# Pacing of the GpSimd embedding gathers with short filler memsets on a scratch row

A Trainium2 kernel in raw Bass, reviewed for correctness before it was run.

## The reference

~~~python
import numpy as np
import jax
import jax.numpy as jnp
def _softmax(x, axis=-1):
    return jax.nn.softmax(x, axis=axis)
def _gelu(x):
    return jax.nn.gelu(x, approximate=True)
def _silu(x):
    return jax.nn.silu(x)
def _sigmoid(x):
    return jax.nn.sigmoid(x)
def _layernorm(x, axis=-1, eps=1e-05):
    m = jnp.mean(x, axis=axis, keepdims=True)
    v = jnp.var(x, axis=axis, keepdims=True)
    return (x - m) / jnp.sqrt(v + eps)
def _scatter_add(tgt, idx, src, axis=0):
    return tgt.at[idx].add(src)
def _segment_sum(src, seg, n):
    return jax.ops.segment_sum(src, seg, n)
kernel_name = 'mk_dlrm_tower_d1_rec_r8_d1bef4'
def setup_inputs(seed: int=0):
    np.random.seed(seed)
    _w = jnp.asarray
    def _rec_inputs():
        import jax
        import jax.numpy as jnp
        _tk = jax.random.key(seed)
        dense_ctx = jax.random.normal(jax.random.fold_in(_tk, 190), (2048, 16), jnp.float32)
        ids = jnp.stack([jax.random.randint(jax.random.fold_in(_tk, 200 + f), (2048,), 0, v, jnp.int32) for f, v in enumerate([1250, 1250, 125000, 125000, 1000, 1250, 1250, 1000, 1250, 1000, 1250, 12500, 1250, 12500, 1250, 125000, 1250, 1250, 1250, 1000, 125000, 12500, 125000, 12500, 1000, 1250])], axis=1)
        tbl_0 = 0.05 * jax.random.normal(jax.random.fold_in(_tk, 500 + 0), (1250, 32), jnp.float32)
        tbl_1 = 0.05 * jax.random.normal(jax.random.fold_in(_tk, 500 + 1), (1250, 32), jnp.float32)
        tbl_2 = 0.05 * jax.random.normal(jax.random.fold_in(_tk, 500 + 2), (125000, 32), jnp.float32)
        tbl_3 = 0.05 * jax.random.normal(jax.random.fold_in(_tk, 500 + 3), (125000, 32), jnp.float32)
        tbl_4 = 0.05 * jax.random.normal(jax.random.fold_in(_tk, 500 + 4), (1000, 32), jnp.float32)
        tbl_5 = 0.05 * jax.random.normal(jax.random.fold_in(_tk, 500 + 5), (1250, 32), jnp.float32)
        tbl_6 = 0.05 * jax.random.normal(jax.random.fold_in(_tk, 500 + 6), (1250, 32), jnp.float32)
        tbl_7 = 0.05 * jax.random.normal(jax.random.fold_in(_tk, 500 + 7), (1000, 32), jnp.float32)
        tbl_8 = 0.05 * jax.random.normal(jax.random.fold_in(_tk, 500 + 8), (1250, 32), jnp.float32)
        tbl_9 = 0.05 * jax.random.normal(jax.random.fold_in(_tk, 500 + 9), (1000, 32), jnp.float32)
        tbl_10 = 0.05 * jax.random.normal(jax.random.fold_in(_tk, 500 + 10), (1250, 32), jnp.float32)
        tbl_11 = 0.05 * jax.random.normal(jax.random.fold_in(_tk, 500 + 11), (12500, 32), jnp.float32)
        tbl_12 = 0.05 * jax.random.normal(jax.random.fold_in(_tk, 500 + 12), (1250, 32), jnp.float32)
        tbl_13 = 0.05 * jax.random.normal(jax.random.fold_in(_tk, 500 + 13), (12500, 32), jnp.float32)
        tbl_14 = 0.05 * jax.random.normal(jax.random.fold_in(_tk, 500 + 14), (1250, 32), jnp.float32)
        tbl_15 = 0.05 * jax.random.normal(jax.random.fold_in(_tk, 500 + 15), (125000, 32), jnp.float32)
        tbl_16 = 0.05 * jax.random.normal(jax.random.fold_in(_tk, 500 + 16), (1250, 32), jnp.float32)
        tbl_17 = 0.05 * jax.random.normal(jax.random.fold_in(_tk, 500 + 17), (1250, 32), jnp.float32)
        tbl_18 = 0.05 * jax.random.normal(jax.random.fold_in(_tk, 500 + 18), (1250, 32), jnp.float32)
        tbl_19 = 0.05 * jax.random.normal(jax.random.fold_in(_tk, 500 + 19), (1000, 32), jnp.float32)
        tbl_20 = 0.05 * jax.random.normal(jax.random.fold_in(_tk, 500 + 20), (125000, 32), jnp.float32)
        tbl_21 = 0.05 * jax.random.normal(jax.random.fold_in(_tk, 500 + 21), (12500, 32), jnp.float32)
        tbl_22 = 0.05 * jax.random.normal(jax.random.fold_in(_tk, 500 + 22), (125000, 32), jnp.float32)
        tbl_23 = 0.05 * jax.random.normal(jax.random.fold_in(_tk, 500 + 23), (12500, 32), jnp.float32)
        tbl_24 = 0.05 * jax.random.normal(jax.random.fold_in(_tk, 500 + 24), (1000, 32), jnp.float32)
        tbl_25 = 0.05 * jax.random.normal(jax.random.fold_in(_tk, 500 + 25), (1250, 32), jnp.float32)
        _rk = jax.random.fold_in(_tk, 7)
        W_top1 = 0.0606339 * jax.random.normal(jax.random.fold_in(_tk, 801), (272, 512), jnp.float32)
        W_top2 = 0.0441942 * jax.random.normal(jax.random.fold_in(_tk, 802), (512, 256), jnp.float32)
        W_top3 = 0.0625 * jax.random.normal(jax.random.fold_in(_tk, 803), (256, 1), jnp.float32)
        b_top1 = jnp.zeros((512,), jnp.float32)
        b_top2 = jnp.zeros((256,), jnp.float32)
        return (dense_ctx, ids, tbl_0, tbl_1, tbl_2, tbl_3, tbl_4, tbl_5, tbl_6, tbl_7, tbl_8, tbl_9, tbl_10, tbl_11, tbl_12, tbl_13, tbl_14, tbl_15, tbl_16, tbl_17, tbl_18, tbl_19, tbl_20, tbl_21, tbl_22, tbl_23, tbl_24, tbl_25, W_top1, b_top1, W_top2, b_top2, W_top3)
    dense_ctx, ids, tbl_0, tbl_1, tbl_2, tbl_3, tbl_4, tbl_5, tbl_6, tbl_7, tbl_8, tbl_9, tbl_10, tbl_11, tbl_12, tbl_13, tbl_14, tbl_15, tbl_16, tbl_17, tbl_18, tbl_19, tbl_20, tbl_21, tbl_22, tbl_23, tbl_24, tbl_25, W_top1, b_top1, W_top2, b_top2, W_top3 = _rec_inputs()
    def _L0_rec_setup():
        import jax, jax.numpy as jnp
        import numpy as np
        M_FIELDS = 26
        H1 = 128
        H2 = 128
        BATCH = 256
        EMB_K = 32
        def _cin_layer(x_prev, x0, W, b):
            return jnp.einsum('bik,bjk,hij->bhk', x_prev, x0, W) + b[None, :, None]
        key = jax.random.key(seed)
        k0, k1, k2, k3, k4 = jax.random.split(key, 5)
        inputs = jax.random.normal(k0, (BATCH, M_FIELDS, EMB_K), dtype=jnp.float32)
        W1 = jax.random.normal(k1, (H1, M_FIELDS, M_FIELDS), dtype=jnp.float32) * 0.05
        b1 = jax.random.normal(k2, (H1,), dtype=jnp.float32) * 0.05
        W2 = jax.random.normal(k3, (H2, H1, M_FIELDS), dtype=jnp.float32) * 0.05
        b2 = jax.random.normal(k4, (H2,), dtype=jnp.float32) * 0.05
        return {'inputs': inputs, 'W1': W1, 'b1': b1, 'W2': W2, 'b2': b2}
    _L0_rec_all = _L0_rec_setup()
    _L0_rec_in = {k: v for k, v in _L0_rec_all.items() if k in ('W1', 'b1', 'W2', 'b2')}
    del _L0_rec_all
    return {'dense_ctx': dense_ctx, 'ids': ids, 'tbl_0': tbl_0, 'tbl_1': tbl_1, 'tbl_2': tbl_2, 'tbl_3': tbl_3, 'tbl_4': tbl_4, 'tbl_5': tbl_5, 'tbl_6': tbl_6, 'tbl_7': tbl_7, 'tbl_8': tbl_8, 'tbl_9': tbl_9, 'tbl_10': tbl_10, 'tbl_11': tbl_11, 'tbl_12': tbl_12, 'tbl_13': tbl_13, 'tbl_14': tbl_14, 'tbl_15': tbl_15, 'tbl_16': tbl_16, 'tbl_17': tbl_17, 'tbl_18': tbl_18, 'tbl_19': tbl_19, 'tbl_20': tbl_20, 'tbl_21': tbl_21, 'tbl_22': tbl_22, 'tbl_23': tbl_23, 'tbl_24': tbl_24, 'tbl_25': tbl_25, 'W_top1': W_top1, 'b_top1': b_top1, 'W_top2': W_top2, 'b_top2': b_top2, 'W_top3': W_top3, 'L0_rec_W1': _L0_rec_in['W1'], 'L0_rec_b1': _L0_rec_in['b1'], 'L0_rec_W2': _L0_rec_in['W2'], 'L0_rec_b2': _L0_rec_in['b2']}
def reference(dense_ctx, ids, tbl_0, tbl_1, tbl_2, tbl_3, tbl_4, tbl_5, tbl_6, tbl_7, tbl_8, tbl_9, tbl_10, tbl_11, tbl_12, tbl_13, tbl_14, tbl_15, tbl_16, tbl_17, tbl_18, tbl_19, tbl_20, tbl_21, tbl_22, tbl_23, tbl_24, tbl_25, W_top1, b_top1, W_top2, b_top2, W_top3, L0_rec_W1, L0_rec_b1, L0_rec_W2, L0_rec_b2):
    import jax
    import jax.numpy as jnp
    def _L0_rec_ref(inputs, W1, b1, W2, b2):
        import jax, jax.numpy as jnp
        import numpy as np
        M_FIELDS = 26
        H1 = 128
        H2 = 128
        BATCH = 256
        EMB_K = 32
        def _cin_layer(x_prev, x0, W, b):
            return jnp.einsum('bik,bjk,hij->bhk', x_prev, x0, W) + b[None, :, None]
        x1 = _cin_layer(inputs, inputs, W1, b1)
        x2 = _cin_layer(x1, inputs, W2, b2)
        res = jnp.concatenate([x1, x2], axis=1)
        return jnp.sum(res, axis=-1)
    e = jnp.stack([tbl_0[ids[:, 0]], tbl_1[ids[:, 1]], tbl_2[ids[:, 2]], tbl_3[ids[:, 3]], tbl_4[ids[:, 4]], tbl_5[ids[:, 5]], tbl_6[ids[:, 6]], tbl_7[ids[:, 7]], tbl_8[ids[:, 8]], tbl_9[ids[:, 9]], tbl_10[ids[:, 10]], tbl_11[ids[:, 11]], tbl_12[ids[:, 12]], tbl_13[ids[:, 13]], tbl_14[ids[:, 14]], tbl_15[ids[:, 15]], tbl_16[ids[:, 16]], tbl_17[ids[:, 17]], tbl_18[ids[:, 18]], tbl_19[ids[:, 19]], tbl_20[ids[:, 20]], tbl_21[ids[:, 21]], tbl_22[ids[:, 22]], tbl_23[ids[:, 23]], tbl_24[ids[:, 24]], tbl_25[ids[:, 25]]], axis=1)
    z = _L0_rec_ref(e, L0_rec_W1, L0_rec_b1, L0_rec_W2, L0_rec_b2)
    z = z.reshape(z.shape[0], -1)
    h = jnp.concatenate([z, dense_ctx], axis=1)
    h = jnp.maximum(h @ W_top1 + b_top1, 0.0)
    h = jnp.maximum(h @ W_top2 + b_top2, 0.0)
    y = h @ W_top3
    return y
_drawn_inputs = setup_inputs
def setup_inputs(seed=0):
    import zlib
    import numpy as np
    out = dict(_drawn_inputs(seed))
    spreads = {'b_top1': (0.0, 2.0), 'b_top2': (0.0, 0.8)}
    factors = {'tbl_0': 8.0,
     'tbl_1': 8.0,
     'tbl_2': 8.0,
     'tbl_3': 8.0,
     'tbl_4': 8.0,
     'tbl_5': 8.0,
     'tbl_6': 8.0,
     'tbl_7': 8.0,
     'tbl_8': 8.0,
     'tbl_9': 8.0,
     'tbl_10': 8.0,
     'tbl_11': 8.0,
     'tbl_12': 8.0,
     'tbl_13': 8.0,
     'tbl_14': 8.0,
     'tbl_15': 8.0,
     'tbl_16': 8.0,
     'tbl_17': 8.0,
     'tbl_18': 8.0,
     'tbl_19': 8.0,
     'tbl_20': 8.0,
     'tbl_21': 7.662,
     'tbl_22': 8.0,
     'tbl_23': 8.0,
     'tbl_24': 8.0,
     'tbl_25': 8.0,
     'L0_rec_W1': 8.0,
     'L0_rec_W2': 4.091,
     'dense_ctx': 5.559}
    for name, (base, spread) in spreads.items():
        noise = np.random.default_rng([zlib.crc32(name.encode()), seed]).standard_normal(out[name].shape)
        drawn = base * np.exp(spread * noise) if base else spread * noise
        out[name] = jnp.asarray(drawn.astype(out[name].dtype))
    for name, factor in factors.items():
        out[name] = (out[name] * factor).astype(out[name].dtype)
    return out
~~~

## The kernel before

This version passed the check below.

Parts that the change does not touch are left out, as marked.

~~~python
from contextlib import ExitStack
import concourse.bass as bass
from concourse import mybir
fp32 = mybir.dt.float32
int32 = mybir.dt.int32
bf16 = mybir.dt.bfloat16
fp32r = mybir.dt.float32r
ALU = mybir.AluOpType
ACT = mybir.ActivationFunctionType
NP = 128
B, F, K = 2048, 26, 32
H = 128
ND = 16
N1, N2 = 512, 256
TILES = B // NP
Q = NP // K
GROUPS = NP // Q
HALF = GROUPS // 2
UNIT = 2
UNITS = GROUPS // UNIT
BANK = 512
HF = F // 2
def tri(r):
    return r * (r + 1) // 2
NPAIR = tri(HF)
CONST = NPAIR
FIELD0 = 96
ROWS = FIELD0 + HF
ONE = F
TS = F + 1
LOW = 64
UPPER = CONST + 1 - LOW
SMALL = 7
TALL = 10
P28, N28 = 0, HF - 1
NU_LAST, MU_SMALL, MU_TALL = 0, 1, 1 + SMALL
P1, N1S = P28 + N28, 4
CROSS = [(0, 4), (4, 7), (7, 10), (10, 13)]
ONE_UPPER = [(1, 3), (2, 3)]
NPACK = P1 + N1S
KP = 96 + UPPER
V_ONE, V_P1 = 0, 1
V_OTHER = V_P1 + N1S
V_OWN = V_OTHER + HF
V_P28 = V_OWN + HF - SMALL
NV = V_P28 + N28
PARTS = 3
SHORTS = 10
PER_BANK = 5
MARK_UNITS = (1, 4, 6, 8, 10, 12, 14, 15)
MARK_TERMS = (6, 12, 18, 24, 30)
def short_fields(rows):
    return sorted(range(F), key=lambda f: rows[f])[:SHORTS]
def build(nc, dense_ctx, ids, short_ids, tables, W_top1, b_top1, W_top2, b_top2, W_top3, W1, b1, W2, b2, out):
    ctx = ExitStack()
    with ctx:
        def sb(name, shape, dt=fp32):
            return ctx.enter_context(nc.sbuf_tensor(name, shape, dt))
        def sem(name):
            return ctx.enter_context(nc.semaphore(name))
        SHORT = short_fields([table.shape[0] for table in tables])
        short_rows_of = [tables[f].shape[0] for f in SHORT]
        SIZES = sorted(set(short_rows_of))
        CHUNK = max(n for n in range(1, NP + 1) if all(size % n == 0 for size in SIZES))
        CHUNKS = [size // CHUNK for size in SIZES]
        OF_SIZE = [[o for o in range(SHORTS) if short_rows_of[o] == size] for size in SIZES]
        FIRST_CHUNK = [sum(rows // CHUNK for rows in short_rows_of[:o]) for o in range(SHORTS + 1)]
        ALL_CHUNKS = FIRST_CHUNK[SHORTS]
        assert all(short_rows_of[o] <= short_rows_of[o + 1] for o in range(SHORTS - 1))
        BY_CHUNK = [min(o for o in range(SHORTS) if short_rows_of[o] > c * CHUNK) for c in range(CHUNKS[-1])]
        ONEHOT_AT = [sum(SHORTS - BY_CHUNK[d] for d in range(c)) for c in range(CHUNKS[-1] + 1)]
        BY_FIELD = sorted(SHORT)
        ROW_PARTS = [BY_FIELD[j:j + PER_BANK] for j in range(0, SHORTS, PER_BANK)]
        idx = sb("idx", [NP, TILES * F], int32)
        emb = [sb(f"emb{n}", [NP, F * K]) for n in range(2)]
        embT = [sb(f"embT{n}", [NP, GROUPS, F]) for n in range(2)]
        diag = sb("diag", [NP, GROUPS, Q, F + 1])
        PAIRS_SIZE, PACK_SIZE = 2 * HALF * 2 * ROWS, NPACK * NP
        work = sb("work", [NP, PAIRS_SIZE + PACK_SIZE])
        pairs = work[:, 0:PAIRS_SIZE].rearrange("p (n g c x) -> p n g c x", n=2, g=HALF, c=2)
        packs = work[:, PAIRS_SIZE:PAIRS_SIZE + PACK_SIZE].rearrange("p (s b) -> p s b", s=NPACK)
        t_area = sb("t_area", [NP, 2 * 2 * TS * NP])
        tsum = t_area[:, :].rearrange("p (n s b) -> p n s b", n=2, s=2 * TS)
        v = sb("v", [NP, NV, H])
        ident = sb("ident", [NP, NP])
        top1_hi, top1_lo = (sb(f"top1_{part}", [NP, 2, N1], fp32r) for part in ("hi", "lo"))
        top1d = sb("top1d", [3 * K, N1 + N2], fp32r)
        top2_hi, top2_lo = (sb(f"top2_{part}", [NP, N1 // NP, N2], fp32r) for part in ("hi", "lo"))
        top3 = sb("top3", [NP, N2])
        b2k = sb("b2k", [NP, 1])
        denseT = sb("denseT", [3 * K, B], fp32r)
        z_hi, z_lo = (sb(f"z_{part}", [NP, 2, 2, NP], fp32r) for part in ("hi", "lo"))
        h1_hi, h1_lo = (sb(f"h1_{part}", [NP, N1], fp32r) for part in ("hi", "lo"))
        y = sb("y", [NP, TILES])
        zero = sb("zero", [NP, 1])
        table_parts = sb("table_parts", [CHUNK, ALL_CHUNKS, PARTS, K], bf16)
        ids_all = sb("ids_all", [CHUNK, SHORTS, NP], int32)
        ids_left = sb("ids_left", [CHUNK, SHORTS, NP], bf16)
        onehot_area = sb("onehot", [NP, ALL_CHUNKS * NP], bf16)
        onehot = onehot_area[0:CHUNK, :].rearrange("p (j b) -> p j b", b=NP)
        first_row_int, first_row = sb("first_row_int", [NP, len(SIZES)], int32), sb("first_row", [NP, len(SIZES)])
        T_SIZE = 2 * TS * NP
        cut = [0, 0]
        def part_of_tsum(n, size):
            cut[n] += size
            assert cut[n] <= T_SIZE
            return t_area[:, n * T_SIZE + cut[n] - size:n * T_SIZE + cut[n]]
        w2raw = part_of_tsum(0, H * F).rearrange("p (i m) -> p i m", m=F)
        w1raw = part_of_tsum(0, F * F).rearrange("p (r c) -> p r c", c=F)
        MOVED = HF * F * HF
        moved = [area[:, 0:MOVED].rearrange("p (x y z) -> p x y z", x=HF, y=F) for area in (work, t_area)]
        assert MOVED <= PAIRS_SIZE and MOVED <= T_SIZE
        w2T = part_of_tsum(1, F * H).rearrange("p (m h) -> p m h", h=H)
        w1p = part_of_tsum(1, 2 * (NPAIR + 1)).rearrange("p (c x) -> p c x", c=2)
        w1s = [part_of_tsum(1, F * HF).rearrange("p (y z) -> p y z", y=F) for c in range(2)]
        onehot_words = onehot_area[:, :].bitcast(fp32)
        chunks_of = [len(of) * chunks for of, chunks in zip(OF_SIZE, CHUNKS)]
        table_at = [F * NPAIR + sum(chunks_of[:size]) * K for size in range(len(SIZES) + 1)]
        raw_tables = [onehot_words[0:CHUNK, lo:hi].rearrange("p (c k) -> p c k", k=K) for lo, hi in zip(table_at, table_at[1:])]
        assert len(SIZES) == 2 and table_at[-1] <= ALL_CHUNKS * NP // 2
        extra = [onehot_words[:, 0:F * NPAIR].rearrange("p (y x) -> p y x", y=F),
                 part_of_tsum(1, F * NPAIR).rearrange("p (y x) -> p y x", y=F)]
        dense_raw = part_of_tsum(1, TILES * ND).rearrange("p (t c) -> p t c", c=ND)
        dense = v[:, 0:TILES * 3 * K // H, :].rearrange("p s h -> p (s h)").rearrange("p (t c) -> p t c", c=3 * K)
        TOP_AT = TILES * 3 * K // H
        top_raw = v[0:3 * K, TOP_AT:TOP_AT + (N1 + N2) // H, :].rearrange("p s h -> p (s h)")
        assert TOP_AT + (N1 + N2) // H <= V_OWN
        top1_raw, top2_raw = (packs[:, 8 * n:8 * n + 8, :].rearrange("p s b -> p (s b)").rearrange("p (a x) -> p a x", a=a)
                              for n, a in enumerate((2, N1 // NP)))
        last_packs = work[:, 0:PACK_SIZE].rearrange("p (s b) -> p s b", s=NPACK)
        assert PACK_SIZE <= PAIRS_SIZE // 2
        last_h1_hi, last_h1_lo = (part[:, :, :, :].rearrange("p a n b -> p (a n b)") for part in (z_hi, z_lo))
        psum = ctx.enter_context(nc.psum_tensor("psum", [NP, 8, BANK], fp32))
        T_BANKS = 3
        z_ps = psum[:, 3, :]
        def h2_ps(t):
            return psum[:, 7 if isinstance(t, int) and t == TILES - 1 else 6, 0:N2]
        h1_ps = psum[:, 4:6, :].rearrange("p c (a n b) -> p (c a) n b", n=2, b=NP)
        def h1_parts(t):
            if isinstance(t, int) and t == TILES - 1:
                return last_h1_hi, last_h1_lo
            return h1_hi[:, :], h1_lo[:, :]
        def rows_ps(part):
            return psum[:, 7 - part, 0:PER_BANK * PARTS * K]
        w1_in, w2_in, b1_in, b2_in = sem("w1_in"), sem("w2_in"), sem("b1_in"), sem("b2_in")
        dense_in, top_in, top3_in = sem("dense_in"), sem("top_in"), sem("top3_in")
        idx_in = sem("idx_in")
        gathered = [[sem(f"gathered{n}_{c}") for c in range(2)] for n in range(2)]
        short_in = [sem(f"short_in{n}") for n in range(2)]
        ids_in = sem("ids_in")
        rows_known = sem("rows_known")
        left_ready = sem("left_ready")
        onehot_ready = sem("onehot_ready")
        rows_full, rows_ready = sem("rows_full"), sem("rows_ready")
        ident_zero, ident_ready = sem("ident_zero"), sem("ident_ready")
        zero_ready, diag_zero = sem("zero_ready"), sem("diag_zero")
        v_zero = sem("v_zero")
        top_zero = sem("top_zero")
        dense_ready = sem("dense_ready")
        dve_own = sem("dve_own")
        sym_ready = sem("sym_ready")
        prep_full = sem("prep_full")
        prep_out = sem("prep_out")
        extra_ready = sem("extra_ready")
        consts_ready = sem("consts_ready")
        embT_ready, diag_ready = sem("embT_ready"), sem("diag_ready")
        pairs_ready = sem("pairs_ready")
        pieces_out, packs_ready = sem("pieces_out"), sem("packs_ready")
        last_packs_zero = sem("last_packs_zero")
        t_full, t_out = sem("t_full"), sem("t_out")
        progress = sem("progress")
        z_full, z_out = sem("z_full"), sem("z_out")
        h1_full, h1_out = sem("h1_full"), sem("h1_out")
        top1_in, top1_ready = sem("top1_in"), sem("top1_ready")
        top2_in, top2_ready = sem("top2_in"), sem("top2_ready")
        z_lo_ready, h1_lo_ready = sem("z_lo_ready"), sem("h1_lo_ready")
        h2_full, y_ready = sem("h2_full"), sem("y_ready")
        stored = sem("stored")
        def rows_in(i, n, c):
            later = sum(f // HF == c for f in range(F) if f not in SHORT)
            return 16 * (later * i + (HF if n == 0 else later))
        w2T_jobs = [range(m, min(m + 4, F)) for m in range(0, F, 4)]
        v_jobs = [([("one", c, 0, CONST + 1 - c) for c in range(2)],
                   [(c, 1, 0, LOW, LOW * c, V_ONE) for c in range(2)]
                   + [(c, 1, LOW, CONST + 1 - c, 32 * ONE_UPPER[c][0], V_P1 + ONE_UPPER[c][1]) for c in range(2)])]
        for j, (lo, hi) in enumerate(CROSS):
            v_jobs.append(([("cross", 0, nu, HF) for nu in range(lo, hi)], [(0, hi - lo, 0, HF, 32 * j, V_P1)]))
        JOBS_W1 = len(v_jobs)
        for c in range(2):
            for lo in range(0, HF, 4):
                hi = min(lo + 4, HF)
                at = (32 * 2 * c, V_P28 + lo) if lo < N28 else (32 * (2 * c + 1), V_P28 + NU_LAST)
                v_jobs.append(([("other", c, nu, CONST + 1) for nu in range(lo, hi)],
                               [(0, hi - lo, 0, LOW, LOW * c, V_OTHER + lo), (0, hi - lo, LOW, CONST + 1, *at)]))
            for lo in range(0, HF, 4):
                moves = []
                for mu in range(lo, min(lo + 4, HF)):
                    rows = tri(mu + 1)
                    if mu < SMALL:
                        moves.append((mu - lo, 1, 0, rows, 32 * (2 * c + 1), V_P28 + MU_SMALL + mu))
                        continue
                    moves.append((mu - lo, 1, 0, min(rows, LOW), LOW * c, V_OWN + mu - SMALL))
                    if mu >= TALL:
                        moves.append((mu - lo, 1, LOW, rows, 32 * (2 * c + 1), V_P28 + MU_TALL + mu - TALL))
                v_jobs.append(([("own", c, mu, tri(mu + 1)) for mu in range(lo, min(lo + 4, HF))], moves))
        DENSE_JOBS = TILES * NP // BANK
        AFTER_W2T = DENSE_JOBS + len(w2T_jobs)
        AFTER_MOVED = AFTER_W2T + F
        AFTER_V0 = AFTER_MOVED + (JOBS_W1 + len(v_jobs)) // 2
        AFTER_V1 = AFTER_V0 + (len(v_jobs) - JOBS_W1) // 4
        PREPS = AFTER_MOVED + len(v_jobs)
        def prep_bank(n):
            return psum[:, 4 + n % 4, :]
        def marks_in(t):
            rows, layer, cross = t + 1 >= 1, t >= 3, t != 1
            return len(MARK_UNITS) + 2 * rows + layer + len(MARK_TERMS) * cross
        block = ctx.enter_context(nc.Block())
        @block.sync
        def _(eng):
            def load_ids_all(t):
                src = short_ids[:, bass.ts(t, NP)].rearrange("(o j) b -> o j b", o=1)
                eng.dma_start(ids_all[:, :, :], src.broadcast_to([CHUNK, SHORTS, NP])).then_inc(ids_in, 16)
            by_quadrant = ids.rearrange("(g q t) f -> q g (t f)", g=GROUPS, q=Q)
            for q in range(Q):
                eng.dma_start(idx[K * q:K * q + K, :], by_quadrant[q]).then_inc(idx_in, 16)
            eng.dma_start(dense_raw.rearrange("p t c -> p (t c)"), dense_ctx.rearrange("(p t) c -> p (t c)", p=NP))\
                .then_inc(dense_in, 16)
            eng.dma_start(w1raw.rearrange("p r c -> p (r c)"), W1.rearrange("h r c -> h (r c)")).then_inc(w1_in, 16)
            eng.dma_start(w2raw.rearrange("p i m -> p (i m)"), W2.rearrange("h i m -> h (i m)")).then_inc(w2_in, 16)
            eng.wait_ge(top_zero, 1)
            for at in (0, K, 2 * K):
                eng.dma_start(top_raw[at:at + ND, 0:N1], W_top1[2 * H:2 * H + ND, :]).then_inc(top_in, 16)
                eng.dma_start(top_raw[at + ND:at + ND + 1, N1:N1 + N2], b_top2.rearrange("(o n) -> o n", o=1)).then_inc(top_in, 16)
                eng.dma_start(top_raw[at + ND:at + ND + 1, 0:N1], b_top1.rearrange("(o n) -> o n", o=1)).then_inc(top_in, 16)
            for c in range(2):
                eng.dma_start(w1p[:, c, NPAIR:NPAIR + 1], b1.rearrange("(h o) -> h o", o=1)).then_inc(b1_in, 16)
            eng.dma_start(b2k[:, :], b2.rearrange("(h o) -> h o", o=1)).then_inc(b2_in, 16)
            for size, of in enumerate(OF_SIZE):
                for j, o in enumerate(of):
                    n = CHUNKS[size]
                    eng.dma_start(raw_tables[size][:, j * n:(j + 1) * n, :].rearrange("p c k -> p (c k)"),
                                  tables[SHORT[o]].rearrange("(p c) k -> p (c k)", c=n)).then_inc(short_in[size], 16)
            eng.dma_start(top1_raw, W_top1[0:2 * H, :].rearrange("(a p) n -> p a n", p=NP)).then_inc(top1_in, 16)
            eng.dma_start(top2_raw, W_top2.rearrange("(a p) n -> p a n", p=NP)).then_inc(top2_in, 16)
            load_ids_all(1)
            eng.dma_start(top3[:, :], W_top3.rearrange("n o -> o n").broadcast_to([NP, N2])).then_inc(top3_in, 16)
            for t in range(2, TILES):
                eng.wait_ge(left_ready, t - 1)
                load_ids_all(t)
            eng.wait_ge(y_ready, TILES)
            eng.dma_start(out.rearrange("(p t) o -> p (t o)", p=NP), y[:, :]).then_inc(stored, 16)
            eng.wait_ge(stored, 16)
        LOADS_TOP = 9
        @block.gpsimd
        def _(eng):
            eng.memset(ident[:, :], 0.0).then_inc(ident_zero, 1)
            eng.wait_ge(ident_zero, 1)
            eng.affine_select(out=ident[:, :], in_=ident[:, :], compare_op=ALU.not_equal, fill=1.0, base=0,
                              pattern=[[-1, NP]], channel_multiplier=1).then_inc(ident_ready, 1)
            for size, n in enumerate(CHUNKS):
                eng.iota(first_row_int[:, size:size + 1], pattern=[[0, 1]], base=0, channel_multiplier=n).then_inc(rows_known, 1)
            def gather(t, paced_by, marks):
                n = t % 2
                fields = [f for f in range(F) if f not in SHORT or isinstance(t, int) and t == 0]
                for j, f in enumerate(fields):
                    mark = marks(j)
                    if mark > 0 and (j == 0 or mark > marks(j - 1)):
                        eng.wait_ge(paced_by, mark)
                        eng.nop(nofuse=True)
                    eng.indirect_dma_start(
                        emb[n][:, f * K:(f + 1) * K], None, tables[f],
                        bass.IndirectOffsetOnAxis(ap=idx[:, t * F + f:t * F + f + 1], axis=0),
                    ).then_inc(gathered[n][f // HF], 16)
            eng.wait_ge(idx_in, 16 * Q)
            eng.nop(nofuse=True)
            gather(0, prep_full, lambda j: 0)
            gather(1, prep_full, lambda j: AFTER_W2T + HF + 2 * j)
            done = 0
            for t in range(2, TILES):
                eng.wait_ge(embT_ready, 2 * (t - 1))
                marked = marks_in(t - 2)
                gather(t, progress, lambda j: done + min(j + 1, marked))
                done += marked
            eng.wait_ge(t_full, UNITS * (TILES - 1) + UNITS // 2)
            eng.memset(last_packs[:, :, :], 0.0).then_inc(last_packs_zero, 1)
        @block.vector
        def _(eng):
            own = 0
            nc.vector.memset(zero[:, :], 0.0).then_inc(zero_ready, 1)
            nc.vector.memset(top_raw[:, :], 0.0).then_inc(top_zero, 1)
            nc.vector.memset(dense, 1.0).then_inc(dve_own, 1)
            own += 1
            eng.wait_ge(dve_own, own)
            whole = dense[:, :, 2 * K:3 * K]
            eng.wait_ge(dense_in, 16)
            nc.vector.tensor_copy(dense[:, :, 2 * K:2 * K + ND], dense_raw).then_inc(dve_own, 1)
            own += 1
            eng.wait_ge(dve_own, own)
            nc.vector.tensor_copy(dense[:, :, 0:K].bitcast(fp32r), whole)
            nc.vector.tensor_copy(dense[:, :, K:2 * K].bitcast(fp32r), whole).then_inc(dve_own, 1)
            own += 1
            eng.wait_ge(dve_own, own)
            nc.vector.tensor_tensor(whole, whole, dense[:, :, 0:K], ALU.subtract).then_inc(dense_ready, 1)
            eng.wait_ge(w1_in, 16)
            diagonal = w1raw.rearrange("p r c -> p (r c)")[:, 0:F * F:F + 1]
            nc.vector.tensor_scalar(diagonal, diagonal, 0.5, None, ALU.mult).then_inc(dve_own, 1)
            own += 1
            eng.wait_ge(dve_own, own)
            w1t = w1raw.rearrange("p r c -> p c r")
            for c in range(2):
                mine = slice(HF * c, HF * c + HF)
                for o in range(2):
                    rows = slice(HF * (c ^ o), HF * (c ^ o) + HF)
                    nc.vector.tensor_tensor(w1s[c][:, HF * o:HF * o + HF, :], w1raw[:, rows, mine],
                                            w1t[:, rows, mine], ALU.add)
                for r in range(HF):
                    rows, cols = HF * c + r, slice(HF * c, HF * c + r + 1)
                    last = nc.vector.tensor_tensor(w1p[:, c, tri(r):tri(r) + r + 1], w1raw[:, rows, cols],
                                                   w1t[:, rows, cols], ALU.add)
            last.then_inc(sym_ready, 1)
            eng.wait_ge(diag_zero, 1)
            for q in range(Q):
                part = slice(K * q, K * q + K)
                nc.vector.memset(diag[part, :, q, ONE], 1.0)
            def make_onehot(t):
                eng.wait_ge(ids_in, 16 * t)
                for size, of in enumerate(OF_SIZE):
                    mine = slice(of[0], of[-1] + 1)
                    last = nc.vector.tensor_scalar(ids_left[:, mine, :], ids_all[:, mine, :],
                                                   first_row[0:CHUNK, size:size + 1], None, ALU.subtract)
                last.then_inc(left_ready, 1)
                eng.wait_ge(left_ready, t)
                for c in range(CHUNKS[-1]):
                    last = nc.vector.tensor_scalar(onehot[:, ONEHOT_AT[c]:ONEHOT_AT[c + 1], :], ids_left[:, BY_CHUNK[c]:SHORTS, :],
                                                   float(c), None, ALU.is_equal)
                last.then_inc(onehot_ready, 1)
            def make_rows(t, n):
                for part, fields in enumerate(ROW_PARTS):
                    eng.wait_ge(rows_full, 2 * (t - 1) + part + 1)
                    of_field = rows_ps(part).rearrange("p (j a k) -> p j k a", a=PARTS, k=K)
                    runs = [j for j, f in enumerate(fields) if j == 0 or fields[j - 1] != f - 1] + [PER_BANK]
                    for lo, hi in zip(runs, runs[1:]):
                        last = nc.vector.tensor_reduce(
                            emb[n][:, fields[lo] * K:(fields[lo] + hi - lo) * K].rearrange("p (j k) -> p j k", k=K),
                            of_field[:, lo:hi], mybir.AxisListType.X, ALU.add)
                last.then_inc(rows_ready, 1)
            eng.wait_ge(rows_known, len(SIZES))
            nc.vector.tensor_copy(first_row[:, :], first_row_int[:, :])
            def split_tables(size, own):
                raw, of = raw_tables[size], OF_SIZE[size]
                eng.wait_ge(short_in[size], 16 * len(of))
                mine = slice(FIRST_CHUNK[of[0]], FIRST_CHUNK[of[-1] + 1])
                for part in range(PARTS):
                    nc.vector.tensor_copy(table_parts[:, mine, part, :], raw).then_inc(dve_own, 1)
                    own += 1
                    eng.wait_ge(dve_own, own)
                    if part + 1 < PARTS:
                        nc.vector.tensor_tensor(raw, raw, table_parts[:, mine, part, :], ALU.subtract).then_inc(dve_own, 1)
                        own += 1
                        eng.wait_ge(dve_own, own)
                return own
            eng.wait_ge(top_in, 16 * LOADS_TOP)
            nc.vector.tensor_copy(top1d[:, :], top_raw[:, :]).then_inc(dve_own, 1)
            own += 1
            eng.wait_ge(dve_own, own)
            nc.vector.tensor_tensor(top1d[K:2 * K, :], top_raw[K:2 * K, :], top1d[K:2 * K, :].bitcast(fp32), ALU.subtract)
            eng.wait_ge(prep_full, DENSE_JOBS)
            nc.vector.memset(v[:, V_P1:V_P1 + N1S, :], 0.0)
            eng.wait_ge(b2_in, 16)
            nc.vector.tensor_scalar(b2k[:, :], b2k[:, :], float(K), None, ALU.mult).then_inc(consts_ready, 1)
            own = split_tables(0, own)
            for c in range(2):
                eng.wait_ge(prep_out, AFTER_W2T + HF * (c + 1))
                for x in range(HF):
                    halves = moved[c][:, x, x:F, x]
                    last = nc.vector.tensor_scalar(halves, halves, 0.5, None, ALU.mult)
                last.then_inc(dve_own, 1)
                own += 1
                eng.wait_ge(dve_own, own)
                by_x = moved[c].rearrange("p x y z -> p y z x")
                for r in range(HF):
                    at = tri(r)
                    nc.vector.memset(extra[c][:, r, at + r:at + r + 1], 0.0)
                    last = nc.vector.tensor_tensor(extra[c][:, r + 1:F, at:at + r + 1], moved[c][:, r, r + 1:F, 0:r + 1],
                                                   by_x[:, r + 1:F, r, 0:r + 1], ALU.add)
                    if r:
                        last = nc.vector.tensor_copy(extra[c][:, r, at:at + r], by_x[:, r, r, 0:r])
                last.then_inc(extra_ready, 1)
            eng.wait_ge(extra_ready, 2)
            nc.vector.memset(pairs[:, :, :, 0, CONST:FIELD0], 1.0)
            nc.vector.memset(pairs[:, :, :, 1, CONST:ROWS], 1.0)
            eng.wait_ge(top1_in, 16)
            nc.vector.tensor_copy(top1_hi[:, :, :], top1_raw).then_inc(dve_own, 1)
            own += 1
            eng.wait_ge(dve_own, own)
            nc.vector.tensor_tensor(top1_lo[:, :, :], top1_raw, top1_hi[:, :, :].bitcast(fp32), ALU.subtract)\
                .then_inc(top1_ready, 1)
            eng.wait_ge(top2_in, 16)
            nc.vector.tensor_copy(top2_hi[:, :, :], top2_raw).then_inc(dve_own, 1)
            own += 1
            eng.wait_ge(dve_own, own)
            nc.vector.tensor_tensor(top2_lo[:, :, :], top2_raw, top2_hi[:, :, :].bitcast(fp32), ALU.subtract)\
                .then_inc(top2_ready, 1)
            eng.wait_ge(top1_ready, 1)
            eng.wait_ge(top2_ready, 1)
            nc.vector.memset(packs[:, :, :], 0.0).then_inc(dve_own, 1)
            own += 1
            eng.wait_ge(dve_own, own)
            def pack(t, n):
                into = packs
                if isinstance(t, int) and t == TILES - 1:
                    into = last_packs
                    eng.wait_ge(last_packs_zero, 1)
                elif not (isinstance(t, int) and t < 1):
                    eng.wait_ge(z_full, t)
                eng.wait_ge(t_out, UNITS * t + UNITS)
                for c in range(2):
                    first, second = 32 * 2 * c, 32 * (2 * c + 1)
                    own_at, other_at = c * TS + c * HF, c * TS + (1 - c) * HF
# ... lines 420 to 456 left out
            def transposes(t, i, n):
                e = embT[n][:, :, :]
                for c in range(2):
                    eng.wait_ge(gathered[n][c], rows_in(i, n, c))
                    if c == 0 and not (isinstance(t, int) and t < 2):
                        eng.wait_ge(diag_ready, 2 * t - 2)
                    nc.vector.transpose(e[:, :, c * HF:(c + 1) * HF].rearrange("p g m -> p m g"),
# ... lines 464 to 466 left out
            def make_pairs(t, n, between=None):
                e = embT[n][:, :, :]
                halves = e.rearrange("p g (c r) -> p g c r", c=2)
                for half in range(2):
                    if half == 1 and between is not None:
                        between()
                    if not (isinstance(t, int) and t < 1):
                        eng.wait_ge(t_full, UNITS * t - UNITS + (UNITS // 2) * (half + 1))
                    g = slice(HALF * half, HALF * half + HALF)
# ... lines 476 to 480 left out
            def tile(t, i, n):
                make_rows(t, n)
                eng.wait_ge(rows_ready, t)
                transposes(t, i, n)
                known = isinstance(t, int)
                make_pairs(t, n, (lambda: make_onehot(t + 1)) if not known or t + 1 < TILES else None)
                if not known or t >= 2:
                    z_low(t - 2, n)
                if not known or t >= 4:
                    make_y(t - 4)
                if not known or t >= 2:
                    pack(t - 1, 1 - n)
                if not known or t >= 3:
                    h1_low(t - 3, 1 - n)
            transposes(0, 0, 0)
# ... lines 496 to 519 left out
        def _(eng):
# ... lines 521 to 544 left out
            def fill_diag(t, n, half, quadrants=range(Q)):
                eng.wait_ge(embT_ready, 2 * t + 2)
                if not (isinstance(t, int) and t < 1):
                    eng.wait_ge(t_full, UNITS * t - UNITS + (UNITS // 2) * (half + 1))
                g = slice(HALF * half, HALF * half + HALF)
# ... lines 550 to 555 left out
            def unit_out(t, n, u):
                if u == 0 and isinstance(t, int) and t == 0:
                    eng.wait_ge(extra_ready, 2)
                if u == 0 and not (isinstance(t, int) and t < 2):
                    eng.wait_ge(z_full, t - 1)
                    eng.wait_ge(packs_ready, t - 1)
# ... lines 562 to 566 left out
            def z_move(t, i, n):
                if not (isinstance(i, int) and i < 1):
                    eng.wait_ge(h1_full, i)
                eng.wait_ge(z_full, t + 1)
                nc.scalar.copy(z_hi[:, 0, n, :], z_ps[:, 0:NP])
                nc.scalar.activation(z_hi[:, 1, n, :], z_ps[:, NP:2 * NP], ACT.Identity, bias=b2k[:, 0:1]).then_inc(z_out, 1)
            def h1_move(t, i, n):
                hi, _ = h1_parts(t)
                if isinstance(t, int) and t == TILES - 1:
                    eng.wait_ge(h1_lo_ready, t)
                elif not (isinstance(t, int) and t < 1):
                    eng.wait_ge(h2_full, t)
                eng.wait_ge(h1_full, i + 1)
                nc.scalar.activation(hi.rearrange("p (a b) -> p a b", b=NP), h1_ps[:, :, n, :],
                                     ACT.Relu).then_inc(h1_out, 1)
            def step(t, i, n):
                known = isinstance(t, int)
                if not known or t < TILES:
                    for u in range(UNITS // 2):
                        unit_out(t, n, u)
                if not known or 3 <= t < TILES:
                    h1_move(t - 3, i - 2 + n, 1 - n)
                if not known or t < TILES:
                    for u in range(UNITS // 2, UNITS):
                        unit_out(t, n, u)
                if known and t == 0:
                    v_out(AFTER_V1, PREPS)
                if not known or t < TILES - 1:
                    for half in range(2):
                        fill_diag(t + 1, 1 - n, half)
                if known and t == TILES - 1:
                    h1_move(t - 2, i - 1, 1)
                if not known or t >= 1:
                    z_move(t - 1, i - 1 + n, 1 - n)
            eng.wait_ge(consts_ready, 1)
# ... lines 602 to 616 left out
        def _(eng):
# ... lines 618 to 662 left out
            def t_units(t, n, half):
                eng.wait_ge(pairs_ready, 2 * t + half + 1)
                eng.wait_ge(diag_ready, 2 * t + half + 1)
                for u in range(half * UNITS // 2, (half + 1) * UNITS // 2):
                    if not isinstance(t, int) or 1 <= t < TILES - 1:
                        for part, at in enumerate((9, 13) if isinstance(t, int) and t == 1 else (3, 9)):
                            if u == at:
                                short_rows(t + 1, part)
                    before = u - T_BANKS if u >= T_BANKS else max(w for w in range(UNITS) if w % T_BANKS == u) - UNITS
                    if not (isinstance(t, int) and UNITS * t + before < 0):
                        eng.wait_ge(t_out, UNITS * t + before + 1)
                    for j in range(UNIT):
# ... lines 675 to 684 left out
            def cin(t, n):
                moments, packed = tsum[:, n], last_packs if isinstance(t, int) and t == TILES - 1 else packs
                eng.wait_ge(packs_ready, t + 1)
                if isinstance(t, int) and t == 0:
                    eng.wait_ge(prep_out, PREPS)
                else:
# ... lines 691 to 704 left out
            def short_rows(t, part):
                eng.wait_ge(onehot_ready, t)
                if isinstance(t, int) and t == 1:
                    eng.wait_ge(prep_out, PREPS)
                else:
                    eng.wait_ge(rows_ready, t - 1)
                    if part == 1 and not (isinstance(t, int) and t < 5):
                        eng.wait_ge(y_ready, t - 4)
                for j, f in enumerate(ROW_PARTS[part]):
# ... lines 714 to 723 left out
            def layer1(i):
                if isinstance(i, int) and i == 0:
                    eng.wait_ge(top1_ready, 1)
                else:
# ... lines 728 to 740 left out
            def layer2(t, n):
                hi, lo = h1_parts(t)
                eng.wait_ge(h1_out, t + 1)
                if isinstance(t, int) and t == 0:
                    eng.wait_ge(top2_ready, 1)
                elif isinstance(t, int) and t == TILES - 1:
                    eng.wait_ge(rows_ready, TILES - 1)
                else:
                    eng.wait_ge(y_ready, t)
                if not (isinstance(t, int) and t + 4 >= TILES):
                    eng.wait_ge(rows_ready, t + 4)
                dst = h2_ps(t)
# ... lines 753 to 762 left out
            def step(t, i, n):
                known = isinstance(t, int)
                if not known or t < TILES:
                    t_units(t, n, 0)
                if n == 1 and (not known or t >= 3):
                    layer1(i - 1)
                if not known or t < TILES:
                    t_units(t, n, 1)
                if not known or 3 <= t < TILES:
                    layer2(t - 3, 1 - n)
                if not known or t >= 2:
                    cin(t - 1, 1 - n)
            eng.wait_ge(consts_ready, 1)
# ... lines 776 to 794 left out
def kernel(**inputs):
# ... lines 796 to 800 left out
    def dram(name):
        a = np.ascontiguousarray(inputs[name])
        arrays[f"in_{name}"] = a
        return nc.dram_tensor(f"in_{name}", a.shape, mybir.dt.from_np(a.dtype), kind="ExternalInput").ap()
    out = nc.dram_tensor("out_y", (B, 1), fp32, kind="ExternalOutput").ap()
# ... lines 806 to 814 left out
~~~

## The change

The change spaces out the indirect gathers that GpSimd issues, so that their descriptors do not crowd the other DMA traffic and the Vector engine's port. After each gather, except the first `EARLY` = 8 of tile 0, GpSimd runs four small memsets on a private one-partition buffer `rest` of 64 floats. The buffer carries no data, and the gathers, their semaphores and their pacing marks stay as they were.

~~~diff
--- before.py
+++ after.py
@@ -48,8 +48,9 @@
 SHORTS = 10
 PER_BANK = 5
 MARK_UNITS = (1, 4, 6, 8, 10, 12, 14, 15)
 MARK_TERMS = (6, 12, 18, 24, 30)
+REST, EARLY = 64, 8
 def short_fields(rows):
     return sorted(range(F), key=lambda f: rows[f])[:SHORTS]
 def build(nc, dense_ctx, ids, short_ids, tables, W_top1, b_top1, W_top2, b_top2, W_top3, W1, b1, W2, b2, out):
     ctx = ExitStack()
@@ -97,8 +98,9 @@
         ids_all = sb("ids_all", [CHUNK, SHORTS, NP], int32)
         ids_left = sb("ids_left", [CHUNK, SHORTS, NP], bf16)
         onehot_area = sb("onehot", [NP, ALL_CHUNKS * NP], bf16)
         onehot = onehot_area[0:CHUNK, :].rearrange("p (j b) -> p j b", b=NP)
+        rest = sb("rest", [1, REST])
         first_row_int, first_row = sb("first_row_int", [NP, len(SIZES)], int32), sb("first_row", [NP, len(SIZES)])
         T_SIZE = 2 * TS * NP
         cut = [0, 0]
         def part_of_tsum(n, size):
@@ -270,8 +272,11 @@
                     eng.indirect_dma_start(
                         emb[n][:, f * K:(f + 1) * K], None, tables[f],
                         bass.IndirectOffsetOnAxis(ap=idx[:, t * F + f:t * F + f + 1], axis=0),
                     ).then_inc(gathered[n][f // HF], 16)
+                    if not (isinstance(t, int) and t == 0 and j < EARLY):
+                        for _ in range(4):
+                            eng.memset(rest[:, :], 0.0)
             eng.wait_ge(idx_in, 16 * Q)
             eng.nop(nofuse=True)
             gather(0, prep_full, lambda j: 0)
             gather(1, prep_full, lambda j: AFTER_W2T + HF + 2 * j)
~~~

## The check

The check is the build for the chip, then a run in the instruction-level simulator with its race detector on. The run must end, and the outputs must be finite and agree with the reference within bounds. The ways it can end:

A. it passes
B. a data race: two accesses to the same memory (SBUF, PSUM or DRAM) that nothing orders, a PSUM bank conflict among them
C. a semaphore race: a wait that different increments can meet, or an increment or clear that is not ordered with a wait and can change what the wait sees
D. deadlock or hang: instructions wait on each other for ever, whether the build finds the cycle, the simulator stops, or the run times out
E. NaN or inf turns up in an output or on the way
F. wrong values: finite, but they differ from the reference by more than the check allows
G. a read of memory that was never written or still holds another tile's data, or an access out of bounds
H. the build refuses the kernel: no space, an operand or instruction that the hardware rules do not allow, or a check of the builder such as low-precision accumulation
I. the chip stops the program with an error

## The review, before the run

**What is new.** There is one SBUF tensor, `rest = sb("rest", [1, REST])`, and four `eng.memset(rest[:, :], 0.0)` after most gathers. Tile 0 gathers all 26 fields, so 18 of them are followed by memsets. Tiles 1 to 15 gather 16 fields each, so 240 more are. That makes 258 × 4 = 1032 memsets, all on GpSimd and all on the same 256 bytes of partition 0.

**Semaphore counts (safe).** The memsets carry no `then_inc` and the change adds no wait. Each gather still gives 16 to `gathered[n][f // HF]`, so `rows_in` is unchanged. Waits on `prep_full`, `embT_ready` and `progress` are lower bounds, and reaching them later on GpSimd cannot lose a count.

**Deadlock (safe).** The memsets wait on nothing. They lengthen the Pool stream, but no edge is added between engines. The final `wait_ge(t_full, ...)` and the memset of `last_packs` keep their places.

**Wait placement (safe).** A paced gather still has `wait_ge`, then `eng.nop(nofuse=True)`, then the DMA. The memsets come after the DMA, so nothing separates a wait from the instruction it guards.

**Effect on real data (safe).** `rest` aliases no view. It is a separate allocation and never an operand of another engine or a DMA. It is never read, so no uninitialised read and no change in values follows.

**Operand rules (safe).** A GpSimd memset of an fp32 `[1, 64]` SBUF row starting at partition 0 is ordinary. PSUM is not involved.

**Space (small doubt).** The tensors before the change sum to about 224,090 bytes per partition. The large ones are `t_area` 55,296, `work` 36,096, `onehot` 23,040, `v` 18,432 and `table_parts` 17,280. The active partition is 229,376 bytes, so the DMA scratch must already be set below its usual 16 KiB in lines not shown. With a 4 KiB scratch, 225,280 bytes remain and 256 more fit. A scratch slightly above 5,000 bytes would leave no room.

**Ordering of the memsets among themselves (least trusted).** Inside `for _ in range(4)`, each memset writes all of `rest` while the previous one may still be in flight. No semaphore stands between them. The next group of four, after the next gather, is in the same state. A `wait_ge(progress, ...)` between groups does not help, because no memset increments anything that such a wait could observe.

The question is whether program order on one engine counts as order for a write after a write. The kernel's own practice says that it does not:
- On GpSimd, `eng.memset(ident[:, :], 0.0).then_inc(ident_zero, 1)` is followed by `eng.wait_ge(ident_zero, 1)` before `affine_select`. That pair is also a read after write.
- On Vector, `nc.vector.memset(dense, 1.0).then_inc(dve_own, 1)` is followed by a wait on `dve_own` before the copy into `dense[:, :, 2 * K:2 * K + ND]`. That pair is purely write after write.
- `eng.wait_ge(top1_ready, 1)` and `eng.wait_ge(top2_ready, 1)` stand before `memset(packs)`. The second guards a write after a read on the same engine.

The visible code shows no overlapping pair on one engine without a semaphore path. The Trainium skill's GPSIMD Engine Reference says that a Pool instruction's completion gates whatever waits on its semaphore and does not hold back the next Pool instruction.

On silicon the overlap is harmless: one core owns partition 0, every value is zero and nobody reads it. A detector that asks for completion of the first access before the start of the second would still report it at the second memset. If it accepts in-order writes from one engine, the version passes. A semaphore on each memset with a wait, or disjoint slices, would close the doubt.

**Numerics (safe).** No arithmetic is touched.

Chances: A 0.34, B 0.56, C 0.01, D 0.02, E 0.005, F 0.01, G 0.01, H 0.04, I 0.005.

Forecast: B

## The result

The version failed with a data race.

~~~text
RaceCondition: Single-core race (core 0)
WRITE(rest) without proper synchronization with prior op WRITE(rest) which is Pool instruction #19, but this WRITE is only synchronized with Pool instructions through #5.
Prior Instruction I-155 :  PL Memset out=[dt.float32@rest_set:[[64, 1], [1, 64]]] mode=Const constant=0 
Current Instruction I-156 :  PL Memset out=[dt.float32@rest_set:[[64, 1], [1, 64]]] mode=Const constant=0 
~~~

## The repair

A later version passed the same check. Against the failing version:

~~~diff
--- before.py
+++ after.py
@@ -43,19 +43,19 @@
 V_OTHER = V_P1 + N1S
 V_OWN = V_OTHER + HF
 V_P28 = V_OWN + HF - SMALL
 NV = V_P28 + N28
 PARTS = 3
 SHORTS = 10
 PER_BANK = 5
 MARK_UNITS = (1, 4, 6, 8, 10, 12, 14, 15)
 MARK_TERMS = (6, 12, 18, 24, 30)
-REST, EARLY = 64, 8
+REST, RESTS, EARLY = 64, 2, 8
 def short_fields(rows):
     return sorted(range(F), key=lambda f: rows[f])[:SHORTS]
 def build(nc, dense_ctx, ids, short_ids, tables, W_top1, b_top1, W_top2, b_top2, W_top3, W1, b1, W2, b2, out):
     ctx = ExitStack()
     with ctx:
         def sb(name, shape, dt=fp32):
             return ctx.enter_context(nc.sbuf_tensor(name, shape, dt))
         def sem(name):
             return ctx.enter_context(nc.semaphore(name))
@@ -164,19 +164,19 @@
         prep_full = sem("prep_full")
         prep_out = sem("prep_out")
         extra_ready = sem("extra_ready")
         consts_ready = sem("consts_ready")
         embT_ready, diag_ready = sem("embT_ready"), sem("diag_ready")
         pairs_ready = sem("pairs_ready")
         pieces_out, packs_ready = sem("pieces_out"), sem("packs_ready")
         last_packs_zero = sem("last_packs_zero")
         t_full, t_out = sem("t_full"), sem("t_out")
-        progress = sem("progress")
+        progress, rested = sem("progress"), sem("rested")
         z_full, z_out = sem("z_full"), sem("z_out")
         h1_full, h1_out = sem("h1_full"), sem("h1_out")
         top1_in, top1_ready = sem("top1_in"), sem("top1_ready")
         top2_in, top2_ready = sem("top2_in"), sem("top2_ready")
         z_lo_ready, h1_lo_ready = sem("z_lo_ready"), sem("h1_lo_ready")
         h2_full, y_ready = sem("h2_full"), sem("y_ready")
         stored = sem("stored")
         def rows_in(i, n, c):
             later = sum(f // HF == c for f in range(F) if f not in SHORT)
@@ -255,33 +255,37 @@
         LOADS_TOP = 9
         @block.gpsimd
         def _(eng):
             eng.memset(ident[:, :], 0.0).then_inc(ident_zero, 1)
             eng.wait_ge(ident_zero, 1)
             eng.affine_select(out=ident[:, :], in_=ident[:, :], compare_op=ALU.not_equal, fill=1.0, base=0,
                               pattern=[[-1, NP]], channel_multiplier=1).then_inc(ident_ready, 1)
             for size, n in enumerate(CHUNKS):
                 eng.iota(first_row_int[:, size:size + 1], pattern=[[0, 1]], base=0, channel_multiplier=n).then_inc(rows_known, 1)
+            rests = []
             def gather(t, paced_by, marks):
                 n = t % 2
                 fields = [f for f in range(F) if f not in SHORT or isinstance(t, int) and t == 0]
                 for j, f in enumerate(fields):
                     mark = marks(j)
                     if mark > 0 and (j == 0 or mark > marks(j - 1)):
                         eng.wait_ge(paced_by, mark)
                         eng.nop(nofuse=True)
                     eng.indirect_dma_start(
                         emb[n][:, f * K:(f + 1) * K], None, tables[f],
                         bass.IndirectOffsetOnAxis(ap=idx[:, t * F + f:t * F + f + 1], axis=0),
                     ).then_inc(gathered[n][f // HF], 16)
-                    if not (isinstance(t, int) and t == 0 and j < EARLY):
-                        for _ in range(4):
-                            eng.memset(rest[:, :], 0.0)
+                    behind = (t > 0 or j >= EARLY) * RESTS
+                    for _ in range(behind):
+                        taken = len(rests)
+                        eng.memset(rest[:, :], 0.0).then_inc(rested, 1)
+                        rests.append(t)
+                        eng.wait_ge(rested, taken + 1)
             eng.wait_ge(idx_in, 16 * Q)
             eng.nop(nofuse=True)
             gather(0, prep_full, lambda j: 0)
             gather(1, prep_full, lambda j: AFTER_W2T + HF + 2 * j)
             done = 0
             for t in range(2, TILES):
                 eng.wait_ge(embT_ready, 2 * (t - 1))
                 marked = marks_in(t - 2)
                 gather(t, progress, lambda j: done + min(j + 1, marked))
~~~

## Which parts matter

Each of these was run through the same check:

- only the part of the repair at lines 52 to 52 (from `REST, EARLY = 64, 8`) of the failing version: failed with a data race, as before
- only the part of the repair at lines 173 to 173 (from `progress = sem("progress")`) of the failing version: failed with a data race, as before
- only the part of the repair at lines 264 to 264 (from `def gather(t, paced_by, marks):`) of the failing version: failed with a data race, as before
- the repair without its part at lines 276 to 278 (from `if not (isinstance(t, int) and t == 0 and j < EARLY):`) of the failing version: failed with a data race, as before

## Why

The fault is in the lines the change added after every gather but the first eight of tile 0:

`for _ in range(4):`
`    eng.memset(rest[:, :], 0.0)`

Every trip writes the whole of `rest`, declared as `sb("rest", [1, REST])` with `REST` = 64. None of these memsets carries a `then_inc`, and nothing waits between one trip and the next. Any two consecutive ones are therefore two writes of the same 64 floats that only Pool's program order separates.

The tool names exactly that. Both instructions are `PL Memset` with `out=[dt.float32@rest_set:[[64, 1], [1, 64]]]`, and the hazard is WRITE(rest) against WRITE(rest). Their numbers, I-155 and I-156, are consecutive. That fits two neighbouring trips of one `range(4)` loop, because a gather stands between two groups.

The first group in code order follows the ninth gather of tile 0 (`j` = 8). Up to there Pool has waited only on `ident_zero` and `idx_in`, since the marks of `gather(0, ...)` are all 0. Of those two, only `ident_zero` is raised by a Pool instruction, so nothing Pool had waited on could cover a later memset. This agrees with "only synchronized with Pool instructions through #5". How the tool numbers Pool instructions is not shown, so #5 and #19 are not tied to lines here. The message does not say which group it met either.

The repair removes the race in the loop body:

`eng.memset(rest[:, :], 0.0).then_inc(rested, 1)`
`rests.append(t)`
`eng.wait_ge(rested, taken + 1)`

`taken` is the number of memsets of `rest` already issued over the whole kernel, since `rests` is created once outside `gather`. Only these memsets raise `rested`, so the k-th wait asks for k, and only completion of the k-th memset can bring the count there. Pool then goes on to the next memset or gather. The wait is inside the loop, so pairs within a group and pairs across groups are both ordered. This is a real order of completion, not a silencing of the check.

The other parts are supports. `rested = sem("rested")` and `rests = []` supply the semaphore and the count. `RESTS` = 2 supplies the number of trips. Alone, each of these three parts failed with the same race. The repair without the loop body failed as well. The loop body alone was not run, and as written it uses names the other parts define.

The drop from four memsets to two is not the cure by reasoning: two unordered writes of `rest` still overlap each other, and so do the last of one group and the first of the next. Two memsets without the semaphore were not run. The run of line 52 alone does not test it, because the failing loop still says `range(4)` and does not read `RESTS`. Four memsets with the semaphore were not run either.

The condition `(t > 0 or j >= EARLY)` selects the same gathers as the old `if`, for the integer `t` that every call shown passes, and has nothing to do with the fault.

## On a chip

Probably only the checker objects: both writes put zero into partition 0 of a buffer that no shown line reads, so either order leaves the same bytes. The Trainium skill's GPSIMD Engine Reference gives partitions 0 to 15 to one core, which starts the next instruction after finishing its share of the one before, so these two writes would not even cross cores. No run on a chip is shown.

## The review in hindsight

The forecast was right, and so was the place: "each memset writes all of `rest` while the previous one may still be in flight. No semaphore stands between them." The deciding step was to ask whether program order on one engine counts as order, and to answer it from the kernel's own habits. The pair of writes to `dense` on Vector, with a wait on `dve_own` between them, is the closest match because it too is a write after a write on one engine. The review also kept the harmless hardware effect apart from the checker's objection.

Its first proposed cure, a semaphore on each memset with a wait, is what the repair does. Its second, disjoint slices, was not run; fixed slices inside `rest` would also have to stay disjoint across all the groups, not only within one group of four.

One remark is true but brief. Of the waits on `top1_ready` and `top2_ready` it says that the second guards a write after a read. The first also follows a read of bytes that the memset overwrites, because `top1_raw` and `top2_raw` are both views of `packs`.

## What to carry to other kernels

When a change adds filler or pacing instructions to a hand-synchronised kernel, treat their scratch buffer like any other: two writes of the same bytes by Pool instructions need a completion semaphore and a wait, or an explicit drain, between them for this race detector, even if nobody reads the bytes. Check consecutive trips of the loop and also the step from one group to the next. A look at how the kernel already separates same-engine writes suggests what the check expects.
